# Prologue schedule and one-hot ring depth reworked, first-layer dense term simplified

A Trainium2 kernel in raw Bass, reviewed for correctness before it was run.

## The reference

~~~python
import numpy as np
import jax
import jax.numpy as jnp
def _softmax(x, axis=-1):
    return jax.nn.softmax(x, axis=axis)
def _gelu(x):
    return jax.nn.gelu(x, approximate=True)
def _silu(x):
    return jax.nn.silu(x)
def _sigmoid(x):
    return jax.nn.sigmoid(x)
def _layernorm(x, axis=-1, eps=1e-05):
    m = jnp.mean(x, axis=axis, keepdims=True)
    v = jnp.var(x, axis=axis, keepdims=True)
    return (x - m) / jnp.sqrt(v + eps)
def _scatter_add(tgt, idx, src, axis=0):
    return tgt.at[idx].add(src)
def _segment_sum(src, seg, n):
    return jax.ops.segment_sum(src, seg, n)
kernel_name = 'mk_dlrm_tower_d1_rec_r8_a4c6dd'
def setup_inputs(seed: int=0):
    np.random.seed(seed)
    _w = jnp.asarray
    def _rec_inputs():
        import jax
        import jax.numpy as jnp
        _tk = jax.random.key(seed)
        dense_ctx = jax.random.normal(jax.random.fold_in(_tk, 190), (2048, 16), jnp.float32)
        ids = jnp.stack([jax.random.randint(jax.random.fold_in(_tk, 200 + f), (2048,), 0, v, jnp.int32) for f, v in enumerate([1000, 1250, 125000, 12500, 1250, 1250, 12500, 125000, 12500, 1000, 125000, 12500, 12500, 125000, 125000, 1000])], axis=1)
        tbl_0 = 0.05 * jax.random.normal(jax.random.fold_in(_tk, 500 + 0), (1000, 16), jnp.float32)
        tbl_1 = 0.05 * jax.random.normal(jax.random.fold_in(_tk, 500 + 1), (1250, 16), jnp.float32)
        tbl_2 = 0.05 * jax.random.normal(jax.random.fold_in(_tk, 500 + 2), (125000, 16), jnp.float32)
        tbl_3 = 0.05 * jax.random.normal(jax.random.fold_in(_tk, 500 + 3), (12500, 16), jnp.float32)
        tbl_4 = 0.05 * jax.random.normal(jax.random.fold_in(_tk, 500 + 4), (1250, 16), jnp.float32)
        tbl_5 = 0.05 * jax.random.normal(jax.random.fold_in(_tk, 500 + 5), (1250, 16), jnp.float32)
        tbl_6 = 0.05 * jax.random.normal(jax.random.fold_in(_tk, 500 + 6), (12500, 16), jnp.float32)
        tbl_7 = 0.05 * jax.random.normal(jax.random.fold_in(_tk, 500 + 7), (125000, 16), jnp.float32)
        tbl_8 = 0.05 * jax.random.normal(jax.random.fold_in(_tk, 500 + 8), (12500, 16), jnp.float32)
        tbl_9 = 0.05 * jax.random.normal(jax.random.fold_in(_tk, 500 + 9), (1000, 16), jnp.float32)
        tbl_10 = 0.05 * jax.random.normal(jax.random.fold_in(_tk, 500 + 10), (125000, 16), jnp.float32)
        tbl_11 = 0.05 * jax.random.normal(jax.random.fold_in(_tk, 500 + 11), (12500, 16), jnp.float32)
        tbl_12 = 0.05 * jax.random.normal(jax.random.fold_in(_tk, 500 + 12), (12500, 16), jnp.float32)
        tbl_13 = 0.05 * jax.random.normal(jax.random.fold_in(_tk, 500 + 13), (125000, 16), jnp.float32)
        tbl_14 = 0.05 * jax.random.normal(jax.random.fold_in(_tk, 500 + 14), (125000, 16), jnp.float32)
        tbl_15 = 0.05 * jax.random.normal(jax.random.fold_in(_tk, 500 + 15), (1000, 16), jnp.float32)
        _rk = jax.random.fold_in(_tk, 7)
        r_x0 = -0.000233584 + 0.999828 * jax.random.normal(jax.random.fold_in(_rk, 101), (2048, 39, 16), jnp.float32)
        W_top1 = 0.0606339 * jax.random.normal(jax.random.fold_in(_tk, 801), (272, 512), jnp.float32)
        W_top2 = 0.0441942 * jax.random.normal(jax.random.fold_in(_tk, 802), (512, 256), jnp.float32)
        W_top3 = 0.0625 * jax.random.normal(jax.random.fold_in(_tk, 803), (256, 1), jnp.float32)
        b_top1 = jnp.zeros((512,), jnp.float32)
        b_top2 = jnp.zeros((256,), jnp.float32)
        return (dense_ctx, ids, tbl_0, tbl_1, tbl_2, tbl_3, tbl_4, tbl_5, tbl_6, tbl_7, tbl_8, tbl_9, tbl_10, tbl_11, tbl_12, tbl_13, tbl_14, tbl_15, r_x0, W_top1, b_top1, W_top2, b_top2, W_top3)
    dense_ctx, ids, tbl_0, tbl_1, tbl_2, tbl_3, tbl_4, tbl_5, tbl_6, tbl_7, tbl_8, tbl_9, tbl_10, tbl_11, tbl_12, tbl_13, tbl_14, tbl_15, r_x0, W_top1, b_top1, W_top2, b_top2, W_top3 = _rec_inputs()
    def _L0_rec_setup():
        import jax, jax.numpy as jnp
        import numpy as np
        B, S, F, D, K = (1024, 16, 39, 16, 16)
        key = jax.random.key(seed)
        k1, k2, k3, k4, k5 = jax.random.split(key, 5)
        xl = jax.random.normal(k1, (B, S, D), dtype=jnp.float32)
        x0 = jax.random.normal(k2, (B, F, D), dtype=jnp.float32)
        w = jnp.broadcast_to(jnp.eye(D, dtype=jnp.float32), (K, D, D)) + 0.02 * jax.random.normal(k3, (K, D, D), dtype=jnp.float32)
        alpha = jnp.ones((S * F, K), dtype=jnp.float32) + 0.02 * jax.random.normal(k4, (S * F, K), dtype=jnp.float32)
        hv = jnp.ones((K, D, 1), dtype=jnp.float32) + 0.02 * jax.random.normal(k5, (K, D, 1), dtype=jnp.float32)
        return {'xl': xl, 'x0': x0, 'w': w, 'alpha': alpha, 'hv': hv}
    _L0_rec_all = _L0_rec_setup()
    _L0_rec_in = {k: v for k, v in _L0_rec_all.items() if k in ('w', 'alpha', 'hv')}
    del _L0_rec_all
    return {'dense_ctx': dense_ctx, 'ids': ids, 'tbl_0': tbl_0, 'tbl_1': tbl_1, 'tbl_2': tbl_2, 'tbl_3': tbl_3, 'tbl_4': tbl_4, 'tbl_5': tbl_5, 'tbl_6': tbl_6, 'tbl_7': tbl_7, 'tbl_8': tbl_8, 'tbl_9': tbl_9, 'tbl_10': tbl_10, 'tbl_11': tbl_11, 'tbl_12': tbl_12, 'tbl_13': tbl_13, 'tbl_14': tbl_14, 'tbl_15': tbl_15, 'r_x0': r_x0, 'W_top1': W_top1, 'b_top1': b_top1, 'W_top2': W_top2, 'b_top2': b_top2, 'W_top3': W_top3, 'L0_rec_w': _L0_rec_in['w'], 'L0_rec_alpha': _L0_rec_in['alpha'], 'L0_rec_hv': _L0_rec_in['hv']}
def reference(dense_ctx, ids, tbl_0, tbl_1, tbl_2, tbl_3, tbl_4, tbl_5, tbl_6, tbl_7, tbl_8, tbl_9, tbl_10, tbl_11, tbl_12, tbl_13, tbl_14, tbl_15, r_x0, W_top1, b_top1, W_top2, b_top2, W_top3, L0_rec_w, L0_rec_alpha, L0_rec_hv):
    import jax
    import jax.numpy as jnp
    def _L0_rec_ref(xl, x0, w, alpha, hv):
        import jax, jax.numpy as jnp
        import numpy as np
        B, S, F, D, K = (1024, 16, 39, 16, 16)
        b, s, d = xl.shape
        f = x0.shape[1]
        A = jnp.repeat(x0, s, axis=1)
        Bm = jnp.repeat(xl, f, axis=2).reshape(b, s * f, d)
        out = jnp.einsum('bnh,bnd,nk,khd,kd->bkh', A, Bm, alpha, w, hv[..., 0])
        return out
    e = jnp.stack([tbl_0[ids[:, 0]], tbl_1[ids[:, 1]], tbl_2[ids[:, 2]], tbl_3[ids[:, 3]], tbl_4[ids[:, 4]], tbl_5[ids[:, 5]], tbl_6[ids[:, 6]], tbl_7[ids[:, 7]], tbl_8[ids[:, 8]], tbl_9[ids[:, 9]], tbl_10[ids[:, 10]], tbl_11[ids[:, 11]], tbl_12[ids[:, 12]], tbl_13[ids[:, 13]], tbl_14[ids[:, 14]], tbl_15[ids[:, 15]]], axis=1)
    z = _L0_rec_ref(e, r_x0, L0_rec_w, L0_rec_alpha, L0_rec_hv)
    z = z.reshape(z.shape[0], -1)
    h = jnp.concatenate([z, dense_ctx], axis=1)
    h = jnp.maximum(h @ W_top1 + b_top1, 0.0)
    h = jnp.maximum(h @ W_top2 + b_top2, 0.0)
    y = h @ W_top3
    return y
_drawn_inputs = setup_inputs
def setup_inputs(seed=0):
    import zlib
    import numpy as np
    out = dict(_drawn_inputs(seed))
    spreads = {'b_top1': (0.0, 0.1), 'b_top2': (0.0, 0.1)}
    factors = {}
    for name, (base, spread) in spreads.items():
        noise = np.random.default_rng([zlib.crc32(name.encode()), seed]).standard_normal(out[name].shape)
        drawn = base * np.exp(spread * noise) if base else spread * noise
        out[name] = jnp.asarray(drawn.astype(out[name].dtype))
    for name, factor in factors.items():
        out[name] = (out[name] * factor).astype(out[name].dtype)
    return out
~~~

## The kernel before

This version passed the check below.

~~~python
import concourse.bass as bass
from concourse import mybir
from contextlib import ExitStack
F32 = mybir.dt.float32
BF16 = mybir.dt.bfloat16
I32 = mybir.dt.int32
F16 = mybir.dt.float16
ALU = mybir.AluOpType
ACT = mybir.ActivationFunctionType
AX = mybir.AxisListType
P = 128
B = 2048
NT, D = 16, 16
NE = NT * D
F, H, K = 39, 16, 16
NW = 8
N1, N2 = 512, 256
SUB = 2
W = SUB * P
STEPS = B // W
LOOPS = (STEPS - 2) // 2
NXR, NSC = 5, 2
NOH = 6
QUADS = H // 4
PB = 5 * QUADS
HALF = PB // 2
X3 = 3 * F
VOCAB = [1000, 1250, 125000, 12500, 1250, 1250, 12500, 125000, 12500, 1000, 125000, 12500, 12500, 125000, 125000, 1000]
DENSE_PAIRS = [(0, 1), (9, 15)]
DENSE = [t for pair in DENSE_PAIRS for t in pair]
NPAIR, NDENSE = len(DENSE_PAIRS), len(DENSE)
GATHERED = [14, 2, 3, 4, 5, 6, 7, 8, 10, 11, 12, 13]
E_WINDOWS = [[14, 2, 3, 4, 5, 6, 13], [6, 7, 8, 10, 11, 12, 13]]
E_WINDOW_OF = [0, 1, 0]
A_COLS = D * 6
B_COL = GATHERED.index(6) * D
NG = len(GATHERED) * D
VP = 125
CHUNKS = {t: VOCAB[t] // VP for t in DENSE}
CHUNK0 = {t: sum(CHUNKS[v] for v in DENSE[:n]) for n, t in enumerate(DENSE)}
NCH = sum(CHUNKS.values())
NA = 5
WINDOW = [min((NE * f) // F, NE - NW) for f in range(F)]
def meets(tables):
    return [c for c in range(3) if any((WINDOW[f] + i) // D in tables for f in range(16 * c, min(16 * c + 16, F)) for i in range(NW))]
assert sorted(GATHERED + DENSE) == list(range(NT))
assert all(t in E_WINDOWS[E_WINDOW_OF[c]] for t in GATHERED for c in meets([t]))
OH_TERMS = [(c, n) for c in range(3) for n in range(NPAIR) if c in meets(DENSE_PAIRS[n])]
NOT = len(OH_TERMS)
C_ID, C_SE, C_BD, C_ROW = 0, P, 4 * P, 4 * P + K
C_END = C_ROW + NCH
B_SX, B_SO, B_ID = 0, 3 * P, (3 + NOT) * P
B_END = B_ID + P
DG, DD = 4, 4
V_W, V_HV, V_B1 = 0, DD * H, DD * H + DD
V_B2, V_W3 = V_B1 + N1 // P, V_B1 + N1 // P + N2 // P
V_END = V_W3 + N2 // P
def interaction_tower(nc, T, out):
    with ExitStack() as ctx:
        def sb(name, shape, dt=F32):
            return ctx.enter_context(nc.sbuf_tensor(name, shape, dt))
        def sem(name):
            return ctx.enter_context(nc.semaphore(name))
        const = sb("const", [P, C_END])
        ident = const[:, C_ID:C_ID + P]
        sel_e = const[:, C_SE:C_SE + 3 * P].rearrange("p (c r) -> p c r", c=3)
        bd_mask = const[:, C_BD:C_BD + K]
        vocab_row = const[:, C_ROW:C_ROW + NCH]
        const_b = sb("const_b", [P, B_END], BF16)
        sel_x = const_b[:, B_SX:B_SX + 3 * P].rearrange("p (c r) -> p c r", c=3)
        ident_b = const_b[:, B_ID:B_ID + P]
        sel_o = const_b[:, B_SO:B_SO + NOT * P].rearrange("p (t r) -> p t r", t=NOT)
        sel_a = sb("sel_a", [P, NA, DG, DD * 64], BF16)
        small = sb("small", [P, NA + NCH, D])
        small_rest = sb("small_rest", [P, NA + NCH, D])
        small_parts = sb("small_parts", [P, NA + NCH, 4, D], BF16)
        idx_flat = sb("idx_flat", [P, NDENSE * B // P], I32)
        idx_flat16 = sb("idx_flat16", [P, NDENSE * B // P], F16)
        idx = sb("idx", [VP, NDENSE, B], F16)
        onehot = [sb(f"onehot{n}", [VP, B], BF16) for n in range(NOH)]
        oh_t = sb("oh_t", [P, NPAIR, B], BF16)
        oh_now = sb("oh_now", [P, NPAIR, W], BF16)
        al_t = sb("al_t", [P, 3, DD, P])
        vectors = sb("vectors", [P, V_END])
        w_t = vectors[:, V_W:V_W + DD * H].rearrange("p (d h) -> p d h", d=DD)
        hv_t = vectors[:, V_HV:V_HV + DD]
        b1 = vectors[:, V_B1:V_B1 + N1 // P]
        b2 = vectors[:, V_B2:V_B2 + N2 // P]
        w3 = vectors[:, V_W3:V_W3 + N2 // P]
        w_diag = sb("w_diag", [P, DD, H * K])
        c01 = sb("c01", [P, 2, H, 32])
        c2 = sb("c2", [P, H // 2, 32])
        w1 = sb("w1", [P, 2, N1])
        w1d = sb("w1d", [64, N1])
        w2 = sb("w2", [P, N1 // P, N2])
        ids = [sb(f"ids{u}", [P, SUB, NT], I32) for u in range(2)]
        x_in = [sb(f"x_in{u}", [P, SUB, F * H]) for u in range(2)]
        e_nat = [sb(f"e_nat{u}", [P, SUB, NG + D]) for u in range(2)]
        x_parts = sb("x_parts", [P, SUB, H, X3], BF16)
        x_part = [x_parts[:, :, :, n * F:(n + 1) * F] for n in range(3)]
        x_rest = sb("x_rest", [P, SUB, H, F])
        x_t = [sb(f"x_t{u}", [X3, H, W], BF16) for u in range(2)]
        e_t = sb("e_t", [P, 2, W])
        dense_all = sb("dense_all", [64, B])
        dense_t = sb("dense_t", [64, W])
        e_rep = [sb(f"e_rep{u}", [P, 3, W]) for u in range(2)]
        prod = sb("prod", [P, PB, 2 * W])
        z = sb("z", [P, 2, W])
        h1 = sb("h1", [P, N1 // P, W])
        h2 = sb("h2", [P, N2 // P, W])
        y = sb("y", [P, B // P])
        y_t = sb("y_t", [B // P, P])
        xr = [ctx.enter_context(nc.psum_tensor(f"xr{k}", [P, 512], F32)) for k in range(NXR)]
        sc = [ctx.enter_context(nc.psum_tensor(f"sc{k}", [P, 512], F32)) for k in range(NSC)]
        zp = ctx.enter_context(nc.psum_tensor("zp", [P, 512], F32))
        AL_BANK = (zp, xr[4], sc[0])
        C_BANK = (zp[:, 0:256], zp[:, 256:512], xr[4][:, 0:256])
        const_in, vectors_in, mlp_in = sem("const_in"), sem("vectors_in"), sem("mlp_in")
        ids_in = [sem(f"ids_in{u}") for u in range(2)]
        x_loaded = [sem(f"x_loaded{u}") for u in range(2)]
        gathered = [sem(f"gathered{u}") for u in range(2)]
        e_read = [sem(f"e_read{u}") for u in range(2)]
        y_out = sem("y_out")
        yt_mm, yt_ready = sem("yt_mm"), sem("yt_ready")
        y_turn = sem("y_turn")
        turn = sem("turn")
        small_in, idx_in, idx_cast, idx_out = (sem(n) for n in ("small_in", "idx_in", "idx_cast", "idx_out"))
        idx_all = [sem(f"idx_all{n}") for n in range(NDENSE)]
        const_b_in, sel_a_in = sem("const_b_in"), sem("sel_a_in")
        small_hi, small_left, small_mid, small_lo = (sem(n) for n in ("small_hi", "small_left", "small_mid", "small_lo"))
        oh_ready = [sem(f"oh_ready{n}") for n in range(NOH)]
        oh_read = [sem(f"oh_read{n}") for n in range(NOH)]
        oh_kept = sem("oh_kept")
        oh_now_ready = sem("oh_now_ready")
        dense_ready = sem("dense_ready")
        zeroed = sem("zeroed")
        diag_ready = sem("diag_ready")
        al_mm, al_ready = sem("al_mm"), sem("al_ready")
        c_mm, c_ready = sem("c_mm"), sem("c_ready")
        hi_done, rest_done, mid_done, lo_done = sem("hi_done"), sem("rest_done"), sem("mid_done"), sem("lo_done")
        sc_full = [sem(f"sc_full{k}") for k in range(NSC)]
        sc_free = [sem(f"sc_free{k}") for k in range(NSC)]
        xr_full = [sem(f"xr_full{k}") for k in range(NXR)]
        mult = [sem(f"mult{k}") for k in range(NXR)]
        contracted = [sem(f"contracted{a}") for a in range(2)]
        z_ready = sem("z_ready")
        ONE = 1
        MLP_USES = ["a0", "a1", "b0", "b1", "y"]
        NEXT_USES = ["x0", "x1", "x2", "x3", "eT", "e01", "e2"]
        MIXED = ["a0", "a1", "b0", "x0", "x1", "x2", "b1", "x3", "eT", "y", "e01", "e2"]
        ORDER = {"pro": NEXT_USES, "first": MIXED, "mid": MIXED, "last": MLP_USES, "end": MLP_USES}
        PER_STEP = len(MIXED)
        assert PER_STEP % NSC == 0 and PB % NXR == 0 and sorted(MIXED) == sorted(MLP_USES + NEXT_USES)
        PER_XR = PB // NXR
        USES0 = len(NEXT_USES)
        AT = {"pro": 0, "first": USES0, "mid": USES0, "last": USES0 + PER_STEP * (STEPS - 1),
              "end": USES0 + PER_STEP * (STEPS - 1) + len(MLP_USES)}
        def scratch(name, phase, s):
            n = AT[phase] + ORDER[phase].index(name)
            return n % NSC, n // NSC + (PER_STEP // NSC * s if phase == "mid" else 0)
        OH_ORDER = [(t, c) for pair in DENSE_PAIRS for c in range(max(CHUNKS[t] for t in pair)) for t in pair if c < CHUNKS[t]]
        x_dram = T["r_x0"].rearrange("(s j p) f h -> p s j (f h)", p=P, j=SUB)
        ids_dram = T["ids"].rearrange("(s j p) t -> p s j t", p=P, j=SUB)
        idx_dram = nc.dram_tensor("idx16", [NDENSE, B], F16, kind="Internal").ap()
        block = ctx.enter_context(nc.Block())
        @block.sync
        def _(sp):
            def load_ids(s, u):
                sp.dma_start(ids[u][:], ids_dram[:, bass.ds(s, 1)].rearrange("p o j t -> p (o j) t")).then_inc(ids_in[u], 16)
            def load_x(s, u):
                sp.dma_start(x_in[u][:], x_dram[:, bass.ds(s, 1)].rearrange("p o j c -> p (o j) c")).then_inc(x_loaded[u], 16)
            sp.dma_start(idx_flat[:], T["small_ids"].rearrange("t (a n) -> (t a) n", a=P // NDENSE)).then_inc(idx_in, 16)
            load_ids(0, 0)
            sp.dma_start(small[:], T["alpha_and_tables"]).then_inc(small_in, 16)
            sp.dma_start(const[:], T["const"]).then_inc(const_in, 16)
            load_x(0, 0)
            sp.wait_ge(idx_cast, 1)
            sp.dma_start(idx_dram.rearrange("t (a n) -> (t a) n", a=P // NDENSE), idx_flat16[:]).then_inc(idx_out, 16)
            sp.dma_start(const_b[:], T["const_b"]).then_inc(const_b_in, 16)
            sp.wait_ge(idx_out, 16)
            for n in range(NDENSE):
                sp.dma_start(idx[:, n, :], idx_dram[n:n + 1, :].to_broadcast([VP, B])).then_inc(idx_all[n], 16)
            sp.dma_start(vectors[:], T["vectors"]).then_inc(vectors_in, 16)
            sp.dma_start(sel_a[:].rearrange("p m g r -> p (m g r)"), T["sel_a"]).then_inc(sel_a_in, 16)
            load_ids(1, 1)
            load_x(1, 1)
            sp.dma_start(w1[:], T["W_top1_z"]).then_inc(mlp_in, 16)
            sp.dma_start(w2[:], T["W_top2"].rearrange("(c p) n -> p c n", p=P)).then_inc(mlp_in, 16)
            sp.dma_start(w1d[:], T["W_top1_dense"]).then_inc(mlp_in, 16)
            sp.dma_start(dense_all[:], T["dense_ctx_t"]).then_inc(mlp_in, 16)
            def ahead(i, u):
                s = 2 * i + u
                sp.wait_ge(gathered[u], 16 * SUB * len(GATHERED) * (i + 1))
                load_ids(s + 2, u)
                sp.wait_ge(rest_done, s + 1)
                load_x(s + 2, u)
            with sp.Fori(0, STEPS // 2 - 1) as i:
                ahead(i, 0)
                ahead(i, 1)
        MLP = 16 * 4
        @block.gpsimd
        def _(pool):
            with pool.Fori(0, STEPS // 2) as i:
                for u in range(2):
                    pool.wait_ge(ids_in[u], 16 * i + 16)
                    pool.wait_ge(e_read[u], i + ONE)
                    pool.sem_inc(turn, 1)
                    for j in range(SUB):
                        for n, t in enumerate(GATHERED):
                            nc.gpsimd.indirect_dma_start(
                                e_nat[u][:, j, n * D:(n + 1) * D], None, T[f"tbl_{t}"],
                                bass.IndirectOffsetOnAxis(ap=ids[u][:, j, t:t + 1], axis=0)).then_inc(gathered[u], 16)
        @block.scalar
        def _(act):
            def hi(i, u):
                act.wait_ge(x_loaded[u], 16 * i + 16)
                nc.scalar.activation(x_part[0], x_in[u][:].rearrange("p j (f h) -> p j h f", h=H),
                                     ACT.Copy).then_inc(hi_done, 1)
            def mid(s):
                act.wait_ge(rest_done, s + 1)
                nc.scalar.activation(x_part[1], x_rest[:], ACT.Copy).then_inc(mid_done, 1)
            act.sem_inc(z_ready, ONE)
            act.wait_ge(small_in, 16)
            act.wait_ge(zeroed, 3)
            nc.scalar.activation(small_parts[:, :, 0, :], small[:], ACT.Copy).then_inc(small_hi, 1)
            act.wait_ge(small_left, 1)
            nc.scalar.activation(small_parts[:, :, 1, :], small_rest[:], ACT.Copy).then_inc(small_mid, 1)
            hi(0, 0)
            mid(0)
            def copy_al():
                for c in range(2):
                    act.wait_ge(al_mm, c + 1)
                    nc.scalar.activation(al_t[:, c], AL_BANK[c][:].rearrange("p (d r) -> p d r", d=DD), ACT.Copy).then_inc(al_ready, 1)
                act.wait_ge(al_mm, 3)
                al2 = AL_BANK[2][:, 0:DD * 64].rearrange("p (d r) -> p d r", d=DD)
                for half in range(2):
                    nc.scalar.activation(al_t[:, 2, :, 64 * half:64 * half + 64], al2, ACT.Copy).then_inc(al_ready, 1)
            def copy_c():
                act.wait_ge(c_mm, 3)
                act.wait_ge(zeroed, 5)
                for c in range(3):
                    c_ps = C_BANK[c].rearrange("p (q a k) -> p q a k", a=2, k=K)
                    for a in range(2):
                        if c < 2:
                            dst = c01[:, c].rearrange("p (q a) k -> p q a k", a=2)[:, :, a, 16 * a:16 * a + 16]
                            src = c_ps[:, :, a, :]
                        else:
                            dst = c2[64 * a:64 * a + 64, :, 16 * a:16 * a + 16]
                            src = c_ps[64 * a:64 * a + 64, :, a, :]
                        nc.scalar.activation(dst, src, ACT.Copy).then_inc(c_ready, 1)
            def keep(n, banks):
                last = max(k for k in range(NCH) if OH_ORDER[k][0] in DENSE_PAIRS[n])
                act.wait_ge(oh_read[last % NOH], last // NOH + 1)
                for g in banks:
                    nc.scalar.activation(oh_t[:, n, g * 512:(g + 1) * 512], xr[g][:], ACT.Copy).then_inc(oh_kept, 1)
            def dense_slice(s):
                nc.scalar.activation(dense_t[:], dense_all[:, bass.ts(s, W)], ACT.Copy).then_inc(dense_ready, 1)
            def oh_slice(s):
                nc.scalar.activation(oh_now[:], oh_t[:, :, bass.ts(s, W)], ACT.Copy).then_inc(oh_now_ready, 1)
            def empty(name, phase, s, u):
                k, before = scratch(name, phase, s)
                bank, free, m = sc[k], sc_free[k], int(name[1]) if name[0] in "abx" else 0
                act.wait_ge(sc_full[k], before + 1)
                if name == "eT":
                    act.sem_inc(e_read[u], 1)
                    nc.scalar.activation(e_t[:], bank[:].rearrange("p (a n) -> p a n", a=2), ACT.Copy).then_inc(free, 1)
                elif name == "e01":
                    nc.scalar.activation(e_rep[u][:, 0:2, :], bank[:].rearrange("p (a n) -> p a n", a=2), ACT.Copy).then_inc(free, 1)
                elif name == "e2":
                    nc.scalar.activation(e_rep[u][:, 2, :], bank[:, 0:W], ACT.Copy).then_inc(free, 1)
                elif name[0] == "x":
                    nc.scalar.activation(x_t[u][:, 4 * m:4 * m + 4, :], bank[0:X3, :].bitcast(BF16).rearrange("p (h n) -> p h n", h=4),
                                         ACT.Copy).then_inc(free, 1)
                elif name[0] == "a":
                    nc.scalar.activation(h1[:, 2 * m, :], bank[:, 0:W], ACT.Relu, bias=b1[:, 2 * m:2 * m + 1])
                    nc.scalar.activation(h1[:, 2 * m + 1, :], bank[:, W:2 * W], ACT.Relu, bias=b1[:, 2 * m + 1:2 * m + 2]).then_inc(free, 1)
                elif name[0] == "b":
                    nc.scalar.activation(h2[:, m, :], bank[:, 0:W], ACT.Relu, bias=b2[:, m:m + 1]).then_inc(free, 1)
                else:
                    act.sem_inc(y_turn, 1)
                    done = {"mid": s - 1, "last": STEPS - 2, "end": STEPS - 1}[phase]
                    nc.scalar.activation(y[:, bass.ts(done, SUB)], bank[:, 0:SUB], ACT.Copy).then_inc(free, 1)
            def step(i, s, u, phase):
                if phase != "last":
                    hi(i, 1 - u)
                for name in ORDER[phase]:
                    if name == "a1" and phase != "last":
                        mid(s + 1)
                    if name == "y":
                        act.wait_ge(contracted[1], s + 1 + ONE)
                        nc.scalar.activation(z[:], zp[:].rearrange("p (a n) -> p a n", a=2), ACT.Copy).then_inc(z_ready, 1)
                    if name == "e01":
                        act.wait_ge(mult[(PB - 1) % NXR], PER_XR * s + ONE)
                    if phase == "first" and name in MLP_USES:
                        k, before = scratch(name, phase, s)
                        act.wait_ge(sc_full[k], before + 1)
                        act.sem_inc(sc_free[k], 1)
                    else:
                        empty(name, phase, s, 1 - u)
                    if name == "a1":
                        dense_slice(s)
                        if phase != "last":
                            oh_slice(s + 1)
            for name in NEXT_USES[:4]:
                empty(name, "pro", 0, 0)
            copy_al()
            keep(0, range(4))
            copy_c()
            nc.scalar.activation(oh_now[:, 0, :], oh_t[:, 0, 0:W], ACT.Copy)
            empty("eT", "pro", 0, 0)
            act.wait_ge(oh_read[(NCH - 1) % NOH], (NCH - 1) // NOH + 1)
            nc.scalar.activation(oh_now[:, 1, :], xr[0][:, 0:W], ACT.Copy).then_inc(oh_now_ready, 1)
            keep(1, range(1))
            act.wait_ge(mlp_in, MLP)
            for name in ("e01", "e2"):
                empty(name, "pro", 0, 0)
            step(0, 0, 0, "first")
            with act.Fori(0, LOOPS) as i:
                step(i + 1, 2 * i + 1, 1, "mid")
                step(i + 1, 2 * i + 2, 0, "mid")
            step(0, STEPS - 1, 1, "last")
            for name in ORDER["end"]:
                empty(name, "end", 0, 0)
            act.wait_ge(yt_mm, 1)
            nc.scalar.activation(y_t[:], zp[0:B // P, 0:P], ACT.Copy).then_inc(yt_ready, 1)
            act.wait_ge(yt_ready, 1)
            act.dma_start(out.rearrange("(c p) o -> c (p o)", p=P), y_t[:]).then_inc(y_out, 16)
            act.wait_ge(y_out, 16)
        @block.vector
        def _(dve):
            def rest(i, u, s):
                dve.wait_ge(hi_done, s + 1)
                dve.wait_ge(x_loaded[u], 16 * i + 16)
                nc.vector.tensor_tensor(x_rest[:], x_in[u][:].rearrange("p j (f h) -> p j h f", h=H),
                                        x_part[0], ALU.subtract).then_inc(rest_done, 1)
            def low(u, s):
                dve.wait_ge(mid_done, s + 1)
                nc.vector.tensor_tensor(x_part[2], x_rest[:], x_part[1],
                                        ALU.subtract).then_inc(lo_done, 1)
            def diagonal():
                dve.wait_ge(vectors_in, 16)
                for dd in range(DD):
                    nc.vector.scalar_tensor_tensor(
                        out=w_diag[:, dd].rearrange("p (h k) -> p h k", k=K),
                        in0=w_t[:, dd].rearrange("p (h o) -> p h o", o=1).to_broadcast([P, H, K]), scalar=hv_t[:, dd:dd + 1],
                        in1=bd_mask.rearrange("p (o k) -> p o k", o=1).to_broadcast([P, H, K]), op0=ALU.mult, op1=ALU.mult).then_inc(diag_ready, 1)
            for k in range(NXR):
                dve.sem_inc(mult[k], ONE)
            nc.vector.memset(small_parts[:, :, 3, :], 0.0).then_inc(zeroed, 1)
            for u in range(2):
                nc.vector.memset(e_nat[u][:, :, NG:], 0.0).then_inc(zeroed, 1)
            dve.wait_ge(idx_in, 16)
            nc.vector.tensor_copy(idx_flat16[:], idx_flat[:]).then_inc(idx_cast, 1)
            nc.vector.memset(c01[:], 0.0).then_inc(zeroed, 1)
            nc.vector.memset(c2[:], 0.0).then_inc(zeroed, 1)
            dve.wait_ge(small_hi, 1)
            nc.vector.tensor_tensor(small_rest[:], small[:], small_parts[:, :, 0, :], ALU.subtract).then_inc(small_left, 1)
            dve.wait_ge(small_mid, 1)
            nc.vector.tensor_tensor(small_parts[:, :, 2, :], small_rest[:], small_parts[:, :, 1, :], ALU.subtract).then_inc(small_lo, 1)
            rest(0, 0, 0)
            dve.wait_ge(const_in, 16)
            for n, (t, c) in enumerate(OH_ORDER):
                if c == 0:
                    dve.wait_ge(idx_all[DENSE.index(t)], 16)
                if n >= NOH:
                    dve.wait_ge(oh_read[n % NOH], n // NOH)
                row = CHUNK0[t] + c
                nc.vector.tensor_scalar(onehot[n % NOH][:], idx[:, DENSE.index(t), :], vocab_row[0:VP, row:row + 1], None,
                                        ALU.is_equal).then_inc(oh_ready[n % NOH], 1)
                if n == 1:
                    low(0, 0)
                if n == 9:
                    diagonal()
            dve.wait_ge(oh_read[(NCH - 1) % NOH], (NCH - 1) // NOH + 1)
            for g in range(1, 4):
                nc.vector.tensor_copy(oh_t[:, NPAIR - 1, g * 512:(g + 1) * 512], xr[g][:]).then_inc(oh_kept, 1)
            def step(i, s, u, phase):
                for name in ("e01", "e2"):
                    k, before = scratch(name, "pro", 0) if phase == "first" else scratch(name, "mid", s - 1)
                    dve.wait_ge(sc_free[k], before + 1)
                for b in range(PB):
                    k, q = b % NXR, b // NXR
                    c = (b % 5) // 2
                    dve.wait_ge(xr_full[k], PER_XR * s + q + 1)
                    if b % HALF == 0:
                        dve.wait_ge(contracted[b // HALF], s + ONE)
                    nc.vector.tensor_tensor(prod[:, b, :].rearrange("p (a n) -> p a n", a=2),
                                            xr[k][:].rearrange("p (a n) -> p a n", a=2),
                                            e_rep[u][:, c:c + 1, :].to_broadcast([P, 2, W]), ALU.mult).then_inc(mult[k], 1)
                    if b == 4 and phase != "last":
                        rest(i, 1 - u, s + 1)
                    if b == 9 and phase != "last":
                        low(1 - u, s + 1)
            step(0, 0, 0, "first")
            with dve.Fori(0, LOOPS) as i:
                step(i + 1, 2 * i + 1, 1, "mid")
                step(i + 1, 2 * i + 2, 0, "mid")
            step(0, STEPS - 1, 1, "last")
        @block.tensor
        def _(pe):
            def fill(name, phase, s):
                k, before = scratch(name, phase, s)
                if not (phase == "pro" and before == 0):
                    pe.wait_ge(sc_free[k], before)
                return sc[k], sc_full[k]
            def emptied(name, phase, s):
                k, before = scratch(name, phase, s)
                pe.wait_ge(sc_free[k], before + 1)
            def transpose_x(g, phase, s):
                bank, full = fill(f"x{g}", phase, s)
                for h in range(4):
                    for j in range(SUB):
                        ins = nc.tensor.transpose(bank[0:X3, :].bitcast(BF16)[:, (h * SUB + j) * P:(h * SUB + j + 1) * P],
                                                  x_parts[:, j, 4 * g + h], ident_b)
                ins.then_inc(full, 1)
            def transpose_e(phase, s, u, count):
                pe.wait_ge(gathered[u], 16 * SUB * len(GATHERED) * count)
                bank, full = fill("eT", phase, s)
                for j in range(SUB):
                    first, second = bank[:, j * P:(j + 1) * P], bank[:, (SUB + j) * P:(SUB + j + 1) * P]
                    nc.tensor.transpose(first[0:A_COLS], e_nat[u][:, j, 0:A_COLS], ident)
                    nc.tensor.matmul(first[A_COLS:P], e_nat[u][:, j, NG - D:NG + D], ident, start=True, stop=True)
                    ins = nc.tensor.transpose(second, e_nat[u][:, j, B_COL:B_COL + P], ident)
                ins.then_inc(full, 1)
            def spread_e(phase, s):
                emptied("eT", phase, s)
                for name, chunks in (("e01", (0, 1)), ("e2", (2,))):
                    bank, full = fill(name, phase, s)
                    for c in chunks:
                        terms = [(sel_e[:, c, :], e_t[:, E_WINDOW_OF[c], :])]
                        terms += [(sel_o[:, n, :], oh_now[:, a, :]) for n, (cc, a) in enumerate(OH_TERMS) if cc == c]
                        for n, (sel, e) in enumerate(terms):
                            if c == 0 and n == 1:
                                pe.wait_ge(oh_now_ready, {"pro": 1, "first": 2, "mid": s + 2}[phase])
                            ins = nc.tensor.matmul(bank[:, (c % 2) * W:(c % 2 + 1) * W], sel, e, start=n == 0, stop=n == len(terms) - 1)
                    ins.then_inc(full, 1)
            def spread_x(b, s, u, phase):
                k, q = b % NXR, b // NXR
                if b % 5 == 0:
                    emptied(f"x{b // 5}", *(("pro", 0) if phase == "first" else ("mid", s - 1)))
                pe.wait_ge(mult[k], PER_XR * s + q + ONE)
                h0, r = 4 * (b // 5), b % 5
                if r < 4:
                    h = h0 + 2 * (r % 2)
                    ins = nc.tensor.matmul(xr[k][:], sel_x[0:X3, r // 2, :], x_t[u][0:X3, h:h + 2, :], start=True, stop=True)
                else:
                    for hh in range(2):
                        ins = nc.tensor.matmul(xr[k][64 * hh:64 * hh + 64, :], sel_x[0:X3, 2, 0:64],
                                               x_t[u][0:X3, h0 + hh:h0 + 4:2, :], start=True, stop=True)
                ins.then_inc(xr_full[k], 1)
            def contract(half, s):
                for b in range(HALF * half + HALF - NXR, HALF * half + HALF):
                    pe.wait_ge(mult[b % NXR], PER_XR * s + b // NXR + 1 + ONE)
                if half == 0:
                    pe.wait_ge(z_ready, s + ONE)
                for m in range(5):
                    for q in range(4):
                        base, pp = 5 * (2 * half + q // 2), q % 2
                        pair = 4 * half + q
                        if m < 4:
                            c, a = m // 2, m % 2
                            lhs = c01[:, c, 2 * pair + a, :]
                            rhs = prod[:, base + 2 * c + pp, a * W:(a + 1) * W]
                        else:
                            lhs, rhs = c2[:, pair, :], prod[:, base + 4, pp * W:(pp + 1) * W]
                        ins = nc.tensor.matmul(zp[32 * q:32 * q + 32, half * W:(half + 1) * W], lhs, rhs,
                                               start=m == 0, stop=m == 4)
                ins.then_inc(contracted[half], 1)
            def first_layer(phase, s, done):
                banks = [fill(f"a{g}", phase, s) for g in range(2)]
                pe.wait_ge(dense_ready, done + 1)
                for mm in range(2):
                    part = slice(mm * W, (mm + 1) * W)
                    for g in range(2):
                        nc.tensor.matmul(banks[g][0][:, part], w1d[32 * g:32 * g + 32, (2 * g + mm) * P:(2 * g + mm + 1) * P],
                                         dense_t[32 * g:32 * g + 32, :], start=True, stop=False)
                    if mm == 0:
                        pe.wait_ge(z_ready, done + 1 + ONE)
                    for g in range(2):
                        for a in range(2):
                            ins = nc.tensor.matmul(banks[g][0][:, part], w1[:, a, (2 * g + mm) * P:(2 * g + mm + 1) * P], z[:, a, :],
                                                   start=False, stop=a == 1)
                        if mm == 1:
                            ins.then_inc(banks[g][1], 1)
            def second_layer(m, phase, s):
                bank, full = fill(f"b{m}", phase, s)
                for c in range(N1 // P):
                    if c % 2 == 0:
                        emptied(f"a{c // 2}", phase, s)
                    ins = nc.tensor.matmul(bank[:, 0:W], w2[:, c, m * P:(m + 1) * P], h1[:, c, :], start=c == 0, stop=c == N1 // P - 1)
                ins.then_inc(full, 1)
            def third_layer(phase, s):
                bank, full = fill("y", phase, s)
                emptied("b1", phase, s)
                for j in range(SUB):
                    for c in range(N2 // P):
                        ins = nc.tensor.matmul(bank[:, j:j + 1], h2[:, c, j * P:(j + 1) * P], w3[:, c:c + 1], start=c == 0, stop=c == N2 // P - 1)
                ins.then_inc(full, 1)
            for a in range(2):
                pe.sem_inc(e_read[a], ONE)
                pe.sem_inc(contracted[a], ONE)
            def sum_alpha(m):
                c, half = m // 2, m % 2
                rows = min(P, F * 16 - m * P)
                for g in range(DG):
                    dst = AL_BANK[c][32 * g:32 * g + 32, 0:DD * (P if c < 2 else 64)].rearrange("p (d r) -> p d r", d=DD)
                    for part in range(3):
                        ins = nc.tensor.matmul(dst[:, :, 64 * half:64 * half + 64],
                                               small_parts[0:rows, m, part:part + 2, :].rearrange("p a k -> p (a k)"),
                                               sel_a[0:rows, m, g].rearrange("p (d r) -> p d r", d=DD), start=part == 0, stop=part == 2)
                if half == 1 or m == NA - 1:
                    ins.then_inc(al_mm, 1)
            def sum_c(c):
                for dd in range(DD):
                    ins = nc.tensor.matmul(C_BANK[c], al_t[:, c, dd, :], w_diag[:, dd, :], start=dd == 0, stop=dd == DD - 1)
                ins.then_inc(c_mm, 1)
            def lookup(n0, n1):
                for n in range(n0, n1):
                    t, c = OH_ORDER[n]
                    pair = DENSE.index(t) // 2
                    side = DENSE.index(t) % 2
                    pe.wait_ge(oh_ready[n % NOH], n // NOH + 1)
                    if pair > 0 and c == 0:
                        pe.wait_ge(oh_kept, 4 * pair)
                    for g in range(4):
                        ins = nc.tensor.matmul(xr[g][64 * side:64 * side + 64, :], small_parts[0:VP, NA + CHUNK0[t] + c].rearrange("p a d -> p (a d)"),
                                               onehot[n % NOH][:, g * 512:(g + 1) * 512], start=c == 0, stop=c == CHUNKS[t] - 1)
                    ins.then_inc(oh_read[n % NOH], 1)
            pe.wait_ge(zeroed, 5)
            pe.wait_ge(small_lo, 1)
            at_x, at_al, at_c, at_e = {3: 0, 4: 1, 5: 2, 6: 3}, {8: 0, 9: 1, 10: 2, 11: 3, 12: 4}, {20: 0, 22: 1, 24: 2}, 26
            assert CHUNKS[DENSE[0]] + CHUNKS[DENSE[1]] <= min(at_c)
            for n in range(NCH):
                lookup(n, n + 1)
                if n in at_x:
                    if at_x[n] == 0:
                        pe.wait_ge(const_b_in, 16)
                        pe.wait_ge(lo_done, 1)
                    transpose_x(at_x[n], "pro", 0)
                if n in at_al:
                    if at_al[n] == 0:
                        pe.wait_ge(sel_a_in, 16)
                    if at_al[n] == NA - 1:
                        emptied("x2", "pro", 0)
                    sum_alpha(at_al[n])
                if n in at_c:
                    if at_c[n] == 0:
                        pe.wait_ge(al_ready, 4)
                        pe.wait_ge(diag_ready, DD)
                    sum_c(at_c[n])
                if n == at_e:
                    pe.wait_ge(const_in, 16)
                    transpose_e("pro", 0, 0, 1)
            spread_e("pro", 0)
            pe.wait_ge(oh_kept, 4 * NPAIR)
            pe.wait_ge(c_ready, 6)
            pe.wait_ge(mlp_in, MLP)
            def step(i, s, u, phase):
                after = {4: ["a"], 9: ["b0"], 14: ["C0", "x0"], 15: ["x1"], 17: ["x2", "b1"], 18: ["x3"],
                         19: ["eT", "C1", "y", "e"]}
                for b in range(PB):
                    spread_x(b, s, u, phase)
                    for piece in after.get(b, []):
                        if piece[0] == "C":
                            contract(int(piece[1]), s)
                        elif piece in MLP_USES + ["a"]:
                            if phase == "first":
                                for use in ["a0", "a1"] if piece == "a" else [piece]:
                                    _, full = fill(use, phase, s)
                                    pe.sem_inc(full, 1)
                            elif piece == "a":
                                first_layer(phase, s, s - 1)
                            elif piece == "y":
                                third_layer(phase, s)
                            else:
                                second_layer(int(piece[1]), phase, s)
                        elif phase == "last":
                            continue
                        elif piece[0] == "x":
                            pe.wait_ge(lo_done, s + 2)
                            transpose_x(int(piece[1]), phase, s)
                        elif piece == "eT":
                            transpose_e(phase, s, 1 - u, i + 1)
                        else:
                            spread_e(phase, s)
            step(0, 0, 0, "first")
            with pe.Fori(0, LOOPS) as i:
                step(i + 1, 2 * i + 1, 1, "mid")
                step(i + 1, 2 * i + 2, 0, "mid")
            step(0, STEPS - 1, 1, "last")
            first_layer("end", 0, STEPS - 1)
            for m in range(2):
                second_layer(m, "end", 0)
            third_layer("end", 0)
            emptied("y", "end", 0)
            nc.tensor.transpose(zp[0:B // P, 0:P], y[:], ident).then_inc(yt_mm, 1)
def shape_constants():
    import numpy as np
    con, conb = np.zeros((P, C_END), np.float32), np.zeros((P, B_END), np.float32)
    sel = np.zeros((P, NA, DG, DD, 64), np.float32)
    con[:, C_ID:C_ID + P] = np.eye(P)
    conb[:, B_ID:B_ID + P] = np.eye(P)
    for f in range(F):
        c = f // 16
        for row0 in ([8 * (f - 16 * c)] if c < 2 else [8 * (f - 32), 64 + 8 * (f - 32)]):
            for i in range(NW):
                row, at = row0 + i, WINDOW[f] + i
                t, d = at // D, at % D
                for part in range(3):
                    conb[part * F + f, B_SX + c * P + row] = 1
                if t in DENSE:
                    n = OH_TERMS.index((c, DENSE.index(t) // 2))
                    for part in range(3):
                        conb[64 * (DENSE.index(t) % 2) + D * part + d, B_SO + n * P + row] = 1
                else:
                    rows = E_WINDOWS[E_WINDOW_OF[c]]
                    con[rows.index(t) * D + d, C_SE + c * P + row] = 1
        m, f8 = f // 8, f % 8
        for i in range(NW):
            for j in range(16):
                for d in range(D):
                    if (256 * f + 16 * j + d) // F == WINDOW[f] + i:
                        sel[16 * f8 + j, m, d // DD, d % DD, 8 * f8 + i] = 1
    for g in range(DG):
        for k in range(K):
            con[32 * g + k, C_BD + k] = 1
    for t in DENSE:
        for c in range(CHUNKS[t]):
            con[:VP, C_ROW + CHUNK0[t] + c] = np.arange(VP) * CHUNKS[t] + c
    return con, conb.astype(mybir.dt.np(BF16)), sel.reshape(P, -1).astype(mybir.dt.np(BF16))
def laid_out(inputs):
    import numpy as np
    a = {name: np.asarray(v) for name, v in inputs.items()}
    small = np.zeros((P, NA + NCH, D), np.float32)
    alpha = a["L0_rec_alpha"]
    for m in range(NA):
        rows = alpha[m * P:(m + 1) * P]
        small[:len(rows), m] = rows
    for t in DENSE:
        small[:VP, NA + CHUNK0[t]:NA + CHUNK0[t] + CHUNKS[t]] = a[f"tbl_{t}"].reshape(VP, CHUNKS[t], D)
    vectors = np.zeros((P, V_END), np.float32)
    for g in range(DG):
        cols = slice(DD * g, DD * g + DD)
        vectors[32 * g:32 * g + K, V_W:V_W + DD * H] = a["L0_rec_w"][:, :, cols].transpose(0, 2, 1).reshape(K, DD * H)
        vectors[32 * g:32 * g + K, V_HV:V_HV + DD] = a["L0_rec_hv"][:, cols, 0]
    for at, name in ((V_B1, "b_top1"), (V_B2, "b_top2"), (V_W3, "W_top3")):
        cols = a[name].reshape(-1, P).T
        vectors[:, at:at + cols.shape[1]] = cols
    w1 = a["W_top1"][0:NE].reshape(K, 2, H // 2, N1).transpose(2, 0, 1, 3).reshape(P, 2, N1)
    dense, w1_dense = np.zeros((2, 32, B), np.float32), np.zeros((2, 32, N1), np.float32)
    dense[:, :D], w1_dense[:, :D] = a["dense_ctx"].T, a["W_top1"][NE:NE + D]
    return {"alpha_and_tables": small, "vectors": vectors, "W_top1_z": w1, "dense_ctx_t": dense.reshape(64, B),
            "W_top1_dense": w1_dense.reshape(64, N1),
            "small_ids": a["ids"][:, DENSE].T}
def kernel(**inputs):
    import numpy as _np
    import concourse.bacc as _bacc
    from concourse.bass_utils import run_bass_kernel_spmd as _run
    nc = _bacc.Bacc("TRN2", target_bir_lowering=False, num_devices=1)
    arrays, T = {}, {}
    const, const_b, sel_a = shape_constants()
    inputs = {**inputs, **laid_out(inputs), "const": const, "const_b": const_b, "sel_a": sel_a}
    for name in inputs:
        a = _np.ascontiguousarray(inputs[name])
        arrays[f"in_{name}_dram"] = a
        T[name] = nc.dram_tensor(f"in_{name}_dram", a.shape, mybir.dt.from_np(a.dtype), kind="ExternalInput").ap()
    out = nc.dram_tensor("out_0_dram", (B, 1), F32, kind="ExternalOutput").ap()
    interaction_tower(nc, T, out)
    r = _run(nc, [arrays], core_ids=[0])
    return r.results[0]["out_0_dram"]
~~~

## The change

The change aims to shorten the prologue and simplify the first MLP layer. The one-hot ring grows from six buffers to eight, so VectorE can run further ahead of the TensorE lookups. The index loads are split around `vectors` and `sel_a`, and the transposes, the alpha sums and the C sums start earlier between lookups. The dense context becomes a plain 16-row operand, and the two halves of the first layer are issued separately, after products 4 and 8 of each step.

~~~diff
--- before.py
+++ after.py
@@ -19,9 +19,9 @@
 W = SUB * P
 STEPS = B // W
 LOOPS = (STEPS - 2) // 2
 NXR, NSC = 5, 2
-NOH = 6
+NOH = 8
 QUADS = H // 4
 PB = 5 * QUADS
 HALF = PB // 2
 X3 = 3 * F
@@ -90,9 +90,9 @@
         w_diag = sb("w_diag", [P, DD, H * K])
         c01 = sb("c01", [P, 2, H, 32])
         c2 = sb("c2", [P, H // 2, 32])
         w1 = sb("w1", [P, 2, N1])
-        w1d = sb("w1d", [64, N1])
+        w1d = sb("w1d", [D, N1])
         w2 = sb("w2", [P, N1 // P, N2])
         ids = [sb(f"ids{u}", [P, SUB, NT], I32) for u in range(2)]
         x_in = [sb(f"x_in{u}", [P, SUB, F * H]) for u in range(2)]
         e_nat = [sb(f"e_nat{u}", [P, SUB, NG + D]) for u in range(2)]
@@ -100,10 +100,10 @@
         x_part = [x_parts[:, :, :, n * F:(n + 1) * F] for n in range(3)]
         x_rest = sb("x_rest", [P, SUB, H, F])
         x_t = [sb(f"x_t{u}", [X3, H, W], BF16) for u in range(2)]
         e_t = sb("e_t", [P, 2, W])
-        dense_all = sb("dense_all", [64, B])
-        dense_t = sb("dense_t", [64, W])
+        dense_all = sb("dense_all", [D, B])
+        dense_t = sb("dense_t", [D, W])
         e_rep = [sb(f"e_rep{u}", [P, 3, W]) for u in range(2)]
         prod = sb("prod", [P, PB, 2 * W])
         z = sb("z", [P, 2, W])
         h1 = sb("h1", [P, N1 // P, W])
@@ -172,22 +172,26 @@
             sp.dma_start(idx_flat[:], T["small_ids"].rearrange("t (a n) -> (t a) n", a=P // NDENSE)).then_inc(idx_in, 16)
             load_ids(0, 0)
             sp.dma_start(small[:], T["alpha_and_tables"]).then_inc(small_in, 16)
             sp.dma_start(const[:], T["const"]).then_inc(const_in, 16)
-            load_x(0, 0)
             sp.wait_ge(idx_cast, 1)
             sp.dma_start(idx_dram.rearrange("t (a n) -> (t a) n", a=P // NDENSE), idx_flat16[:]).then_inc(idx_out, 16)
+            load_x(0, 0)
             sp.dma_start(const_b[:], T["const_b"]).then_inc(const_b_in, 16)
             sp.wait_ge(idx_out, 16)
-            for n in range(NDENSE):
+            def load_idx(n):
                 sp.dma_start(idx[:, n, :], idx_dram[n:n + 1, :].to_broadcast([VP, B])).then_inc(idx_all[n], 16)
+            load_idx(0)
+            load_idx(1)
             sp.dma_start(vectors[:], T["vectors"]).then_inc(vectors_in, 16)
             sp.dma_start(sel_a[:].rearrange("p m g r -> p (m g r)"), T["sel_a"]).then_inc(sel_a_in, 16)
+            load_idx(2)
+            load_idx(3)
             load_ids(1, 1)
             load_x(1, 1)
             sp.dma_start(w1[:], T["W_top1_z"]).then_inc(mlp_in, 16)
             sp.dma_start(w2[:], T["W_top2"].rearrange("(c p) n -> p c n", p=P)).then_inc(mlp_in, 16)
-            sp.dma_start(w1d[:], T["W_top1_dense"]).then_inc(mlp_in, 16)
+            sp.dma_start(w1d[:], T["W_top1"][NE:NE + D]).then_inc(mlp_in, 16)
             sp.dma_start(dense_all[:], T["dense_ctx_t"]).then_inc(mlp_in, 16)
             def ahead(i, u):
                 s = 2 * i + u
                 sp.wait_ge(gathered[u], 16 * SUB * len(GATHERED) * (i + 1))
@@ -465,24 +469,19 @@
                             lhs, rhs = c2[:, pair, :], prod[:, base + 4, pp * W:(pp + 1) * W]
                         ins = nc.tensor.matmul(zp[32 * q:32 * q + 32, half * W:(half + 1) * W], lhs, rhs,
                                                start=m == 0, stop=m == 4)
                 ins.then_inc(contracted[half], 1)
-            def first_layer(phase, s, done):
-                banks = [fill(f"a{g}", phase, s) for g in range(2)]
+            def first_layer(g, phase, s, done):
+                bank, full = fill(f"a{g}", phase, s)
                 pe.wait_ge(dense_ready, done + 1)
                 for mm in range(2):
-                    part = slice(mm * W, (mm + 1) * W)
-                    for g in range(2):
-                        nc.tensor.matmul(banks[g][0][:, part], w1d[32 * g:32 * g + 32, (2 * g + mm) * P:(2 * g + mm + 1) * P],
-                                         dense_t[32 * g:32 * g + 32, :], start=True, stop=False)
+                    part, cols = slice(mm * W, (mm + 1) * W), slice((2 * g + mm) * P, (2 * g + mm + 1) * P)
+                    nc.tensor.matmul(bank[:, part], w1d[:, cols], dense_t[:], start=True, stop=False)
                     if mm == 0:
                         pe.wait_ge(z_ready, done + 1 + ONE)
-                    for g in range(2):
-                        for a in range(2):
-                            ins = nc.tensor.matmul(banks[g][0][:, part], w1[:, a, (2 * g + mm) * P:(2 * g + mm + 1) * P], z[:, a, :],
-                                                   start=False, stop=a == 1)
-                        if mm == 1:
-                            ins.then_inc(banks[g][1], 1)
+                    for a in range(2):
+                        ins = nc.tensor.matmul(bank[:, part], w1[:, a, cols], z[:, a, :], start=False, stop=a == 1)
+                ins.then_inc(full, 1)
             def second_layer(m, phase, s):
                 bank, full = fill(f"b{m}", phase, s)
                 for c in range(N1 // P):
                     if c % 2 == 0:
@@ -527,10 +526,9 @@
                                                onehot[n % NOH][:, g * 512:(g + 1) * 512], start=c == 0, stop=c == CHUNKS[t] - 1)
                     ins.then_inc(oh_read[n % NOH], 1)
             pe.wait_ge(zeroed, 5)
             pe.wait_ge(small_lo, 1)
-            at_x, at_al, at_c, at_e = {3: 0, 4: 1, 5: 2, 6: 3}, {8: 0, 9: 1, 10: 2, 11: 3, 12: 4}, {20: 0, 22: 1, 24: 2}, 26
-            assert CHUNKS[DENSE[0]] + CHUNKS[DENSE[1]] <= min(at_c)
+            at_x, at_al, at_c, at_e = {2: 0, 3: 1, 4: 2, 5: 3}, {6: 0, 7: 1, 8: 2, 9: 3, 10: 4}, {13: 0, 15: 1, 17: 2}, 26
             for n in range(NCH):
                 lookup(n, n + 1)
                 if n in at_x:
                     if at_x[n] == 0:
@@ -555,22 +553,21 @@
             pe.wait_ge(oh_kept, 4 * NPAIR)
             pe.wait_ge(c_ready, 6)
             pe.wait_ge(mlp_in, MLP)
             def step(i, s, u, phase):
-                after = {4: ["a"], 9: ["b0"], 14: ["C0", "x0"], 15: ["x1"], 17: ["x2", "b1"], 18: ["x3"],
+                after = {4: ["a0"], 8: ["a1"], 9: ["b0"], 14: ["C0", "x0"], 15: ["x1"], 17: ["x2", "b1"], 18: ["x3"],
                          19: ["eT", "C1", "y", "e"]}
                 for b in range(PB):
                     spread_x(b, s, u, phase)
                     for piece in after.get(b, []):
                         if piece[0] == "C":
                             contract(int(piece[1]), s)
-                        elif piece in MLP_USES + ["a"]:
+                        elif piece in MLP_USES:
                             if phase == "first":
-                                for use in ["a0", "a1"] if piece == "a" else [piece]:
-                                    _, full = fill(use, phase, s)
-                                    pe.sem_inc(full, 1)
-                            elif piece == "a":
-                                first_layer(phase, s, s - 1)
+                                _, full = fill(piece, phase, s)
+                                pe.sem_inc(full, 1)
+                            elif piece[0] == "a":
+                                first_layer(int(piece[1]), phase, s, s - 1)
                             elif piece == "y":
                                 third_layer(phase, s)
                             else:
                                 second_layer(int(piece[1]), phase, s)
@@ -587,9 +584,10 @@
             with pe.Fori(0, LOOPS) as i:
                 step(i + 1, 2 * i + 1, 1, "mid")
                 step(i + 1, 2 * i + 2, 0, "mid")
             step(0, STEPS - 1, 1, "last")
-            first_layer("end", 0, STEPS - 1)
+            for m in range(2):
+                first_layer(m, "end", 0, STEPS - 1)
             for m in range(2):
                 second_layer(m, "end", 0)
             third_layer("end", 0)
             emptied("y", "end", 0)
@@ -646,12 +644,9 @@
     for at, name in ((V_B1, "b_top1"), (V_B2, "b_top2"), (V_W3, "W_top3")):
         cols = a[name].reshape(-1, P).T
         vectors[:, at:at + cols.shape[1]] = cols
     w1 = a["W_top1"][0:NE].reshape(K, 2, H // 2, N1).transpose(2, 0, 1, 3).reshape(P, 2, N1)
-    dense, w1_dense = np.zeros((2, 32, B), np.float32), np.zeros((2, 32, N1), np.float32)
-    dense[:, :D], w1_dense[:, :D] = a["dense_ctx"].T, a["W_top1"][NE:NE + D]
-    return {"alpha_and_tables": small, "vectors": vectors, "W_top1_z": w1, "dense_ctx_t": dense.reshape(64, B),
-            "W_top1_dense": w1_dense.reshape(64, N1),
+    return {"alpha_and_tables": small, "vectors": vectors, "W_top1_z": w1, "dense_ctx_t": a["dense_ctx"].T,
             "small_ids": a["ids"][:, DENSE].T}
 def kernel(**inputs):
     import numpy as _np
     import concourse.bacc as _bacc
~~~

## The check

The check is the build for the chip, then a run in the instruction-level simulator with its race detector on. The run must end, and the outputs must be finite and agree with the reference within bounds. The ways it can end:

A. it passes
B. a data race: two accesses to the same memory (SBUF, PSUM or DRAM) that nothing orders, a PSUM bank conflict among them
C. a semaphore race: a wait that different increments can meet, or an increment or clear that is not ordered with a wait and can change what the wait sees
D. deadlock or hang: instructions wait on each other for ever, whether the build finds the cycle, the simulator stops, or the run times out
E. NaN or inf turns up in an output or on the way
F. wrong values: finite, but they differ from the reference by more than the check allows
G. a read of memory that was never written or still holds another tile's data, or an access out of bounds
H. the build refuses the kernel: no space, an operand or instruction that the hardware rules do not allow, or a check of the builder such as low-precision accumulation
I. the chip stops the program with an error

## The review, before the run

**SBUF space (least trusted).** `NOH = 8` adds two `[VP, B]` BF16 tensors of 4096 bytes per partition each. All tensors live in one `ExitStack`, so nothing is returned before the end. Shrinking `w1d`, `dense_all` and `dense_t` from 64 rows to `D` saves nothing, because a tensor with fewer partitions still reserves its bytes on all 128.

Bytes per partition, in order of allocation:
- `const` 2248, `const_b` 1792 (NOT = 3), `sel_a` 10240: 14280.
- `small`, `small_rest` and `small_parts` 9984, the two `idx_flat` tensors 384, `idx` 16384: 41032.
- `onehot` 8 × 4096 = 32768: 73800.
- `oh_t` 8192, `oh_now` 1024, `al_t` 6144, `vectors` 304, `w_diag` 4096, `c01` 4096, `c2` 1024: 98680.
- `w1` 4096, `w1d` 2048, `w2` 4096, `ids` 256, `x_in` 9984, `e_nat` 3328: 122488.
- `x_parts` 7488, `x_rest` 4992, `x_t` 16384, `e_t` 2048: 153400.
- `dense_all` 8192, `dense_t` 1024, `e_rep` 6144, `prod` 40960: 209720.
- `z` 2048: 211768. `h1` 4096: 215864. `h2`, `y` and `y_t` bring the total to 218488.

The Trainium skill's page "SBUF — State Buffer" gives 224 KiB active and about 208 KiB usable (212992 bytes) once the 16 KiB DMA-descriptor scratch is taken out. The old total was 210296, which fitted with about 2.6 KiB to spare. The new total is over by about 5.4 KiB, and `h1` is the first tensor that does not fit. Even seven buffers would need 214392. The kernel passes only if the scratch is not reserved in this build. The gathers through `nc.gpsimd.indirect_dma_start` are software-generated DMAs, which use that scratch.

**Removed assertion, C sums at n = 13, 15, 17.** `C_BANK` lies in `zp` and `xr[4]`, while lookups write only `xr[0..3]`. `pe.wait_ge(al_ready, 4)` orders the sums after all alpha copies, which end at al_mm 3 (n = 10). ACT then sits in `keep(0)` until lookup 17. That lookup is issued before `sum_c(2)` and needs nothing further from ACT. Lookup 18 waits for `oh_kept` 4, which `keep(0)` supplies. There is no cycle and no shared bank.

**One-hot counts with eight slots.** Chunk 17 is slot 1, count 3 (n = 1, 9, 17). Chunk 33 is slot 1, count 5. The reuse wait `oh_read[n % NOH], n // NOH` matches. Safe.

**Earlier x and alpha pieces.** PE at n = 2 waits for `lo_done`, and DVE issues `low(0, 0)` after one-hot 1. `sum_alpha(4)` writes `sc[0]` after `emptied("x2")`, and `eT` comes after the `al_ready` wait. `diagonal()` follows one-hot 9, which needs only lookup 1, so the `diag_ready` wait at n = 13 can be met. Safe.

**SP order.** `load_x(0, 0)` now follows the `idx_cast` wait. DVE reaches that cast with only memsets and `idx_in` ahead of it, so no cycle forms. Each index row keeps its own semaphore. Safe.

**First layer.** Both halves still alternate `sc[0]` and `sc[1]` in the `MIXED` order, and each adds one to its full semaphore. `dense_slice(s)` follows the emptying of a1, so PE has finished reading `dense_t`. There are eight slices, and the end phase waits for 8. `z` is rewritten only at "y", after both halves. In the first phase the dummy a0 and a1 increments remain balanced. Safe.

**Shapes and numerics.** `w1d[:, cols]` and `dense_t` are 16-row operands starting at partition 0. `T["W_top1"][NE:NE + D]` holds rows 256 to 271, and `dense_ctx_t` is (16, 2048). `mlp_in` still counts four loads. Each column half begins with `start=True`, and the previous group in that bank is finished by then. The mathematics is unchanged, since the removed rows were zero padding and a second copy of the 16 dense rows.

Chances: A 0.14, B 0.02, C 0.01, D 0.02, E 0.005, F 0.01, G 0.005, H 0.78, I 0.01

Forecast: H

## The result

The version was refused by the build.

~~~text
AssertionError: ran out of SBUF while allocating tensor h1 (dt.float32[128, 4, 256]); need 4096B, have 1024B (base=228320, top=229344)
  line 663, in kernel: interaction_tower(nc, T, out)
  line 109, in interaction_tower: h1 = sb("h1", [P, N1 // P, W])
  line 61, in sb: return ctx.enter_context(nc.sbuf_tensor(name, shape, dt))
~~~

## The repair

A later version passed the same check. Against the failing version:

~~~diff
--- before.py
+++ after.py
@@ -20,7 +20,7 @@
 STEPS = B // W
 LOOPS = (STEPS - 2) // 2
 NXR, NSC = 5, 2
-NOH = 8
+NOH = 10
 QUADS = H // 4
 PB = 5 * QUADS
 HALF = PB // 2
@@ -77,7 +77,6 @@
         idx_flat = sb("idx_flat", [P, NDENSE * B // P], I32)
         idx_flat16 = sb("idx_flat16", [P, NDENSE * B // P], F16)
         idx = sb("idx", [VP, NDENSE, B], F16)
-        onehot = [sb(f"onehot{n}", [VP, B], BF16) for n in range(NOH)]
         oh_t = sb("oh_t", [P, NPAIR, B], BF16)
         oh_now = sb("oh_now", [P, NPAIR, W], BF16)
         al_t = sb("al_t", [P, 3, DD, P])
@@ -105,6 +104,7 @@
         dense_t = sb("dense_t", [D, W])
         e_rep = [sb(f"e_rep{u}", [P, 3, W]) for u in range(2)]
         prod = sb("prod", [P, PB, 2 * W])
+        onehot = [prod[0:VP, 2 * n:2 * n + 2, :].rearrange("p a n -> p (a n)").bitcast(BF16) for n in range(NOH)]
         z = sb("z", [P, 2, W])
         h1 = sb("h1", [P, N1 // P, W])
         h2 = sb("h2", [P, N2 // P, W])
@@ -310,6 +310,7 @@
             copy_al()
             keep(0, range(4))
             copy_c()
+            act.wait_ge(oh_kept, 4)
             nc.scalar.activation(oh_now[:, 0, :], oh_t[:, 0, 0:W], ACT.Copy)
             empty("eT", "pro", 0, 0)
             act.wait_ge(oh_read[(NCH - 1) % NOH], (NCH - 1) // NOH + 1)
@@ -369,7 +370,7 @@
                 if n >= NOH:
                     dve.wait_ge(oh_read[n % NOH], n // NOH)
                 row = CHUNK0[t] + c
-                nc.vector.tensor_scalar(onehot[n % NOH][:], idx[:, DENSE.index(t), :], vocab_row[0:VP, row:row + 1], None,
+                nc.vector.tensor_scalar(onehot[n % NOH], idx[:, DENSE.index(t), :], vocab_row[0:VP, row:row + 1], None,
                                         ALU.is_equal).then_inc(oh_ready[n % NOH], 1)
                 if n == 1:
                     low(0, 0)
~~~

## Which parts matter

Each of these was run through the same check:

- the repair without its part at lines 23 to 23 (from `NOH = 8`) of the failing version: passed the check
- the repair without its part at lines 372 to 372 (from `nc.vector.tensor_scalar(onehot[n % NOH][:], idx[:, DENSE.index(t), :],`) of the failing version: passed the check
- only the part of the repair at lines 23 to 23 (from `NOH = 8`) of the failing version: was refused by the build ("AssertionError: ran out of SBUF while allocating tensor prod (dt.float32[128, 20, 512]); need 40960B, have 35840B (base=193504, top=229344) /   line 663, in kernel: interaction_tower(nc, T, out) /   line 107, in interaction_tower: prod = sb("prod", [P, PB, 2 * W])")
- the repair without its part at lines 80 to 80 (from `onehot = [sb(f"onehot{n}", [VP, B], BF16) for n in range(NOH)]`) of the failing version: was refused by the build ("AssertionError: ran out of SBUF while allocating tensor prod (dt.float32[128, 20, 512]); need 40960B, have 35840B (base=193504, top=229344) /   line 665, in kernel: interaction_tower(nc, T, out) /   line 107, in interaction_tower: prod = sb("prod", [P, PB, 2 * W])")
- the repair without its part at lines 313 to 313 (from `nc.scalar.activation(oh_now[:, 0, :], oh_t[:, 0, 0:W], ACT.Copy)`) of the failing version: failed with a data race ("RaceCondition: Single-core race (core 0) / READ(oh_t) without proper synchronization with prior op WRITE(oh_t) which is Activation instruction #13, but this READ is only synchronized with Activation instructions through #12. / Prior Instruction I-309 : ACT Activation wait:S[oh_read7]>=2 out=[dt.bfloat16@oh_t_set:[[4096, 128], [1, 512]]] in=[dt.float32@xr0_set:[[512, 128], [1, 512]], 0, 1, 0] func=ActivationFunctionType.Copy  update:S[oh_kept]++1")
- only the part of the repair at lines 108 to 108 (from `z = sb("z", [P, 2, W])`) of the failing version: was refused by the build, as before

## Why

**The refusal.** `NOH = 8` makes `onehot = [sb(f"onehot{n}", [VP, B], BF16) for n in range(NOH)]` allocate eight tensors of 2048 × 2 = 4096 bytes per partition. That is 8192 bytes more than with six. Every `sb` tensor stays open in one `ExitStack`, so the one-hot ring still holds its space when the main-loop tensors are allocated.

The tensors up to and including `z` come to 211768 bytes per partition. The message gives base=228320, which is 16552 more. The same 16552 separates the sum of sizes (176952) from base=193504 in the `prod` refusal with ten buffers. The Trainium skill's page "SBUF — State Buffer" accounts for 16384 of it, the DMA-descriptor scratch. The remaining 168 is not shown; rounding `const` and `vectors` up to 32 bytes would explain 40.

229344 − 228320 = 1024, and `h1` needs 4 × 256 × 4 = 4096. With `h2`, `y` and `y_t` (2624) the kernel is 5696 bytes over. With six buffers the same sum ends at 226848, which leaves 2496. Cutting `w1d`, `dense_all` and `dense_t` to `D` rows returns nothing, since an allocation takes its bytes on all 128 partitions.

**The repair of space.** The allocating list is removed, and `onehot` becomes BF16 views of `prod[0:VP, 2 * n:2 * n + 2, :]`. Two rows of 512 fp32 are exactly 4096 bytes, and ten views fill the 20 rows of `prod`. This is a cure: the one-hots are used only in the prologue. Before its first product VectorE waits on `oh_read[(NCH - 1) % NOH]`, the last lookup's increment.

Removing the list is needed, because the repair without that part is refused at `prod`. Adding the views alone, with the list kept, is refused as before. `NOH = 10` alone makes space worse. The repair passes without `NOH = 10`, and also without dropping `[:]` in the `tensor_scalar` call, so neither is part of the cure.

**A second fault behind the refusal.** The repair without `act.wait_ge(oh_kept, 4)` fails with a race on `oh_t`. ACT writes `oh_t` in `keep(0, range(4))`, then runs `copy_c()`, then reads `oh_t[:, 0, 0:W]` into `oh_now`. No wait on `oh_kept` stands between them on ACT.

The earlier version had the ordering by way of TensorE. Lookup 18 waits for `oh_kept` 4, and the C sums came at n = 20, 22 and 24. ACT's `act.wait_ge(c_mm, 3)` therefore implied that the four copies were done. `assert CHUNKS[DENSE[0]] + CHUNKS[DENSE[1]] <= min(at_c)` (18 <= 20) kept that order in place.

The change moves the sums to n = 13, 15 and 17 and deletes the assertion. Of ACT's own work, `c_mm` now carries nothing later than `al_ready` 4. ACT's activations, counted from one, are two for the small parts, `hi`, `mid`, four x copies and four alpha copies. The alpha copies end at #12 and `keep(0)` starts at #13, which matches the message's "through #12". The added wait restores the missing order and does not merely quiet the detector.

**Not settled.** The repair without both optional parts at once was not run. Six buffers with only the added wait was not run either.

## On a chip

The refusal stops any program from being built; by "SBUF — State Buffer" the space is really short, since the software-generated gathers need the 16 KiB scratch. The hidden race on `oh_t` is less clear: "VectorE: DVE Perf Modes" reports stale same-engine reads when no semaphore separates them, but also that one intervening VectorE op removed them. Here nine ScalarE copies lie between the first write and the read, so nothing shown proves harm on a chip.

## The review in hindsight

The forecast was right in letter, cause and tensor. The deciding step was adding every allocation with real sizes, including "a tensor with fewer partitions still reserves its bytes on all 128", and setting the sum against about 208 KiB usable. Its running total of 211768 before `h1` differs from the tool's base by the scratch and 168 bytes.

There is one real flaw, in the paragraph on the removed assertion. It concludes "There is no cycle and no shared bank" and stops at deadlock and banks. It did not ask what order the assertion protected.

The review had placed the C sums at n = 13, 15 and 17 and had noted that lookup 18 waits for `oh_kept` 4. From there, `copy_c()`'s wait on `c_mm` could no longer cover the writes of `oh_t` that ACT reads in the next activation. The run without the added wait shows that race, while the review gave B only 0.02. It did not change the first failure.

## What to carry to other kernels

When a ring is deepened in a kernel that never frees its tensors, add up bytes per partition with the DMA scratch included, and count nothing saved for fewer partitions. A buffer used only in a prologue is a candidate to share space with one first written after it; check that waits order all its reads and writes before the first new write.

When work is moved earlier and an assertion about its position is deleted, find which semaphore carried an order through that position. A read after a write on the same engine may have been covered only by another engine's wait, and once the move takes that cover away it needs a wait or an explicit drain of its own.
